# A change to a kernel

A Trainium2 kernel in raw Bass. Each change is traced through the code before it is run; then its result is given, and at the end why.

## The inputs

From the reference program:

~~~python
kernel_name = 'mk_decoder_postln_d1_seqx_r8_d3d1ed'
~~~

The reference program's inputs, by name, type and shape:

~~~text
x: float32 [64, 64, 256]
ctx_2048: float32 [64, 64, 256]
L0_attn_qkv_w: float32 [768, 256]
L0_attn_qkv_b: float32 [768]
L0_attn_out_w: float32 [256, 256]
L0_attn_out_b: float32 [256]
L0_attn_alibi_slopes: float32 [16]
L0_xattn_Wh: float32 [2, 128, 128]
L0_xattn_wg_w: float32 [256, 256]
L0_xattn_wo_w: float32 [256, 256]
L0_xattn_gn_gamma: float32 [256]
L0_xattn_gn_beta: float32 [256]
L0_ffn_gate_w: float32 [64, 256]
L0_ffn_experts_w1: float32 [64, 176, 256]
L0_ffn_experts_w2: float32 [64, 256, 176]
L0_ffn_shared_gate_up: float32 [704, 256]
L0_ffn_shared_down: float32 [256, 352]
~~~

## The kernel

This version passes the check below. Parts that the changes do not touch are left out, as marked.

~~~python
from contextlib import ExitStack
import math
import numpy as np
import concourse.bass as bass
from concourse import mybir
F32 = mybir.dt.float32
BF16 = mybir.dt.bfloat16
I32 = mybir.dt.int32
U32 = mybir.dt.uint32
ACT = mybir.ActivationFunctionType
ALU = mybir.AluOpType
AX = mybir.AxisListType.X
P = 128
B, S, D = 64, 64, 256
T = B * S
NT = T // P
H, HD = 16, 16
VD = HD + 1
RH = 2
E, I, K = 64, 176, 6
IC = I // 2
SH = 2 * I
SC = 3
SE = (0, P, SH - P)
BLOCKS = T * K // P + E
FILL = 4
BW = BLOCKS + 8
WS1, WS2 = 4, 8
ROW = D + 2 * K
NOWHERE = 1 << 20
SPARE = BLOCKS - 1
HUGE = 3e38
CHOSEN = 1 << 16
ORD = NT + 1
ORDER = [8 * m + 2 * g + par for g in range(4) for m in range(2) for par in range(2)]
LN_EPS, GN_EPS = 1e-5, 1e-3
PAGE = ("need", "start", "filled", "beyond", "taken", "base", "place", "moved", "kept", "top")
PER_TILE = {"pt_ready": 2, "pt_evac": 2, "w1_copied": 4, "w2_copied": 4, "h_ready": 2, "gu_ready": 2, "uplace_done": 2, "page_steps": len(PAGE)}
IM = 128
IR = I - IM
IQ = 64
W1 = 2 * (IM + IQ)
UW = W1 + 2 * D
QUAD_CREDIT = {"ux_evac": 4, "silu_done": 5, "y_evac": 6}
CREDIT = 6
def decoder_layer(nc, a, out):
    listd = nc.dram_tensor("expert_rows", ((BLOCKS + 1) * P, ROW), F32, kind="Internal").ap()
    yd = nc.dram_tensor("expert_results", (T * K, D), F32, kind="Internal").ap()
    with ExitStack() as ctx:
        def sb(name, shape, dt=F32):
            return ctx.enter_context(nc.sbuf_tensor(name, shape, dt))
        sems = {}
        def sem(name):
            if name not in sems:
                sems[name] = ctx.enter_context(nc.semaphore(name))
            return sems[name]
        def ev(name, t):
            n = PER_TILE.get(name, 1)
            return sem(name), (t + 1 + CREDIT) * n
        def paged(step, t):
            return sem("page_steps"), (t + CREDIT) * len(PAGE) + PAGE.index(step) + 1
        def clipped(name, t):
            return ev(name, min(t, NT - 1) if isinstance(t, int) else t)
        def half(name, t, h):
            return sem(name), (t + CREDIT) * 2 + h + 1
        def credit(eng, *names):
            for name in names:
                eng.sem_inc(sem(name), QUAD_CREDIT.get(name, CREDIT) * PER_TILE.get(name, 1))
        def drain(lags, ways, since, until=None):
            deep = -(-max(l for l, _ in lags) // ways) * ways
            for s in range(NT + since, NT + (deep if until is None else until)):
                for l, f in lags:
                    if 0 <= s - l < NT:
                        f((s - l) // ways, (s - l) % ways)
        def tiles(eng, lags, ways=2, until=None):
            deep = -(-max(l for l, _ in lags) // ways) * ways
            for s in range(deep):
                for l, f in lags:
                    if s - l >= 0:
                        f((s - l) // ways, (s - l) % ways)
            with eng.Fori(0, (NT - deep) // ways) as i:
                for r in range(ways):
                    for l, f in lags:
                        f(i + (deep + r - l) // ways, (r - l) % ways)
            drain(lags, ways, 0, until)
        def but_last(f):
            def stage(k, u):
                if not (isinstance(k, int) and 2 * k + u == NT - 1):
                    f(k, u)
            return stage
        def expert_of(group, v):
            return (group & (E - 1)) + ((group >> (4 + 2 * v)) & 3) if v else group & (E - 1)
        def quad(name, q):
            return sem(name), q + 1 + QUAD_CREDIT[name]
# ... lines 95 to 97 left out
            def words_of(q):
                return [eng.value_load(table[0:1, bass.ds(q * per + v, 1)], min_val=0, max_val=top - 1) for v in range(per)]
# ... lines 100 to 126 left out
                    def load_ahead(s):
                        for l in ahead:
                            for n in range(s * per, (s + 1) * per):
                                eng.reg_load(ahead[l][n], table[0:1, bass.ds(i * (2 * per) + (deep - l + 2) * per + n, 1)])
# ... lines 131 to 136 left out
        def const(name, src, shape, dt=F32):
            consts[name] = (sb("c_" + name, shape, dt), src)
            return consts[name][0]
# ... lines 140 to 180 left out
        def part(shape):
            n = math.prod(shape)
            flat = arena[:, taken[0]:taken[0] + n]
            taken[0] += n
            names = "abc"[:len(shape)]
            return flat.rearrange(f"p ({' '.join(names)}) -> p {' '.join(names)}", **dict(zip(names[1:], shape[1:])))
# ... lines 187 to 233 left out
        fill, after, offset, need, jump, base, place, current = (
            sb(n, [P, E]) for n in ("fill", "after", "offset", "need", "jump", "base", "place", "current"))
# ... lines 236 to 264 left out
        def carve(count, n):
            i = x_used[0]
            x_used[0] += count * n
            return arena[:, i:i + count * n].rearrange("p (b n) -> p b n", b=count)
# ... lines 269 to 284 left out
        psum = ctx.enter_context(nc.psum_tensor("psum", [P, 8, 512], F32))
        def bank(i, n=2):
            return psum[:, i, 0:n * P].rearrange("p (c n) -> p c n", c=n)
# ... lines 288 to 307 left out
        def rows(t):
            return bass.ds(t * P, P)
        def slot(buf, t):
            names = "bcd"[:len(buf.shape) - 2]
            spaced = " ".join(names)
            return buf[:, bass.ds(t, 1)].rearrange(f"p a {spaced} -> p (a {names[0]}) {' '.join(names[1:])}")
        def load(eng, dst, src, name):
            eng.dma_start(dst, src).then_inc(sem(name), 16)
        def ld(name, k, u, n=1):
            return sem(f"{name}{u}"), 16 * n * (k + 1)
        def stored(name, k, u):
            return sem(f"{name}{u}"), 16 * (k + 1)
        def prime(eng, *names):
            for name in names:
                n = primed[0]
                primed[0] += 1
                eng.dma_start(junk[0:1, n:n + 1], a["ident"][0:1, n:n + 1]).then_inc(sem(name), 16)
        def two(stage):
            return lambda k, u: stage(2 * k + u // 2, u % 2)
# ... lines 327 to 332 left out
        def load_consts(eng, name, wanted):
            for c in wanted:
                eng.dma_start(consts[c][0][:], consts[c][1]).then_inc(sem(name), 16)
        def settle(eng):
            eng.sem_inc(sem("waits_passed"), 1)
        @block.sync
        def _(sp):
            load_consts(sp, "qkv_consts", qkv_consts[0:1])
            for t in range(2):
                load(sp, xt[t][:], a["x_t"][:, t * P:(t + 1) * P].rearrange("(c p) n -> p c n", p=P), f"xt_ld{t}")
            load_consts(sp, "first_consts", first_consts)
            sp.wait_ge(sem("zeroed"), 4)
            def load_a(k, u):
                t = 2 * k + u
                sp.wait_ge(*ev("xnb_done", t - 2))
                load(sp, xn[u][:], a["x"][rows(2 * k + u), :], f"xn_ld{u}")
# ... lines 349 to 355 left out
            def load_b(k, u):
                t = 2 * k + u
                sp.wait_ge(*ev("a_added", t - 2))
                load(sp, cbt[u][:], a["ctx_t"][:, bass.ds(t * P, P)].rearrange("(c p) n -> p c n", p=P), f"cbt_ld{u}")
            tiles(sp, [(0, load_a), (0, fill), (6, load_b)])
            def load_c(k, u):
                t = 4 * k + u
                sp.wait_ge(*ev("zw_ready", t - 4))
                load(sp, cn[u], a["ctx"][rows(t), :], f"cn_ld{u}")
            sp.wait_ge(*ev("s_ready", NT - 1))
            tiles(sp, [(0, load_c)], ways=4)
            prime(sp, "out_st0", "out_st1", "out_st2", "out_st3")
            sp.wait_ge(*ev("zw_ready", NT - 1))
            def load_up(e, i):
                sp.dma_start(ring1[:, i, :], a["w_experts"][bass.ds(e, 1), :, 0:W1].rearrange("a p n -> (a p) n"))\
                  .then_inc(sem("w1_ld"), 16)
            def load_down(e, i):
                sp.dma_start(ring2[:, i, :], a["w_experts"][bass.ds(e, 1), :, W1:UW].rearrange("a p n -> (a p) n"))\
                  .then_inc(sem("w2_ld"), 16)
            def when_free(e, slots, loaded, copied):
                done = sp.value_load(first[0:1, bass.ds(e - slots + 1, 1)], min_val=0, max_val=BLOCKS)
                sp.wait_ge(sem(loaded), 16 * e)
                settle(sp)
                sp.wait_ge(sem(copied), done + 4 * CREDIT)
                settle(sp)
            for e in range(WS2):
                if e:
                    sp.wait_ge(sem("w2_ld"), 16 * e)
                    if e < WS1:
                        sp.wait_ge(sem("w1_ld"), 16 * e)
                if e < WS1:
                    load_up(e, e)
                load_down(e, e)
            sp.wait_ge(sem("tables"), 1)
            for e in range(WS1, WS2 - 1):
                when_free(e, WS1, "w1_ld", "w1_copied")
                load_up(e, e % WS1)
            with sp.Fori(0, (E - WS2) // WS2) as k:
                for i in range(WS2):
                    e = WS2 * k + i + WS2 - 1
                    when_free(e, WS1, "w1_ld", "w1_copied")
                    load_up(e, (i + WS2 - 1) % WS1)
                    when_free(e + 1, WS2, "w2_ld", "w2_copied")
                    load_down(e + 1, i)
            when_free(E - 1, WS1, "w1_ld", "w1_copied")
            load_up(E - 1, (E - 1) % WS1)
            units = sp.value_load(units_n[0:1, 0:1], min_val=T * K // P // 8, max_val=BLOCKS // 8)
            for u in range(2):
                sp.wait_ge(sem(f"y_out{u}"), units * 64 + 16)
                settle(sp)
            def load_e(k, u):
                t = 4 * k + u
                sp.wait_ge(*ev("ln3_sum", t - 4))
                load(sp, y6[u].rearrange("p k n -> p (k n)"),
                     yd.rearrange("(t k) n -> t (k n)", k=K)[rows(t), :], f"y6_ld{u}")
            tiles(sp, [(0, load_e)], ways=4)
        @block.tensor
        def _(pe):
            credit(pe, "qk_ready", "v_ready", "s_ready", "pt_ready", "o_ready", "ot_ready", "r_ready",
                   "xbt_ready", "mxt_ready", "a_added", "zw_ready", "co_ready", "ct_ready",
                   "cr_ready", "x2t_ready", "lg_ready", "gu_ready", "rank_ready", "sd_ready",
                   "ux_ready", "h_ready", "y_ready")
            pe.wait_ge(sem("qkv_consts"), n_qkv)
            def project_v(k, u):
                t = 2 * k + u
                pe.wait_ge(*ld("xt_ld", k, u))
                pe.wait_ge(*ev("v_evac", t - 1))
                pe.wait_ge(*ev("ot_evac", t - 3))
                if isinstance(t, int) and t == 1:
                    pe.wait_ge(sem("first_consts"), n_first)
                    for h in range(RH):
                        m = pe.matmul(ps_ot[:, h, :], wht[:, h, :], wht[:, h, :], start=True, stop=True)
                    m.then_inc(sem("m2_ready"), 1)
                for b in range(2):
                    for c in range(2):
                        for par in range(2):
                            col = 2 * D + par * P
                            q = pe.matmul(ps_v[par * S:(par + 1) * S, b, :], xt[u][:, c, b * S:(b + 1) * S],
                                          wqkv[:, c, col:col + P], start=c == 0, stop=c == 1)
                q.then_inc(sem("v_ready"), 1)
            def project_qk(k, u):
                t = 2 * k + u
                pe.wait_ge(*ev("q_evac", t - 1))
                for m in range(2):
                    for ps, first_col in ((ps_q, 0), (ps_k, D)):
                        for c in range(2):
                            col = first_col + m * P
                            q = pe.matmul(ps[m], wqkv[:, c, col:col + P], xt[u][:, c, :],
                                          start=c == 0, stop=c == 1)
                q.then_inc(sem("qk_ready"), 1)
            def prob_transpose(h):
                def stage(k, u):
                    t = 2 * k + u
                    if h == 0:
                        pe.wait_ge(*ev("exp_done", t))
                    pe.wait_ge(*half("pt_evac", t + h - 1, 1 - h))
                    for g in range(4):
                        g2 = 4 * h + g
                        q = pe.transpose(ps_pt[:, g, :], prob[u][:, 2 * g2:2 * g2 + 2, :]
                                         .rearrange("p a s -> p (a s)"), ident[:])
                    q.then_inc(sem("pt_ready"), 1)
                return stage
            def out_project(k, u):
                t = 2 * k + u
                pe.wait_ge(*ev("ot_evac", t))
                pe.wait_ge(*clipped("s_read", t + 2))
                pe.wait_ge(*ev("ln1_sum", t - 1))
                for c in range(2):
                    q = pe.matmul(ps_r, ot[u][:, c, :], wout[:, c, :], start=c == 0, stop=c == 1)
                q.then_inc(sem("r_ready"), 1)
            def scores(k, u):
                t = 2 * k + u
                pe.wait_ge(*ev("q_evac", t))
                pe.wait_ge(*ev("s_read", t - 1))
                pe.wait_ge(*ev("xbt_evac", t - 5))
                pe.wait_ge(*ev("mxt_evac", t - 6))
                if not isinstance(t, int) or t > 6:
                    pe.wait_ge(*ev("a_kept", t - 7))
                for m in range(2):
                    for g in range(4):
                        for b in range(2):
                            q = pe.matmul(ps_s[b * S:(b + 1) * S, g, m * 2 * S:(m + 1) * 2 * S],
                                          qt[u][32 * g:32 * g + 32, m, b * S:(b + 1) * S],
                                          kt[u][32 * g:32 * g + 32, m, :, b * S:(b + 1) * S],
                                          start=True, stop=True)
                q.then_inc(sem("s_ready"), 1)
            def out_transpose(k, u):
                t = 2 * k + u
                pe.wait_ge(*ev("o_norm", t))
                pe.wait_ge(*clipped("v_evac", t + 2))
                for c in range(2):
                    q = pe.transpose(ps_ot[:, c, :], on[u][:, c * P:(c + 1) * P], ident[:])
                q.then_inc(sem("ot_ready"), 1)
            def attend(k, u):
                t = 2 * k + u
                pe.wait_ge(*ev("pt_evac", t))
                pe.wait_ge(*ev("v_evac", t))
                pe.wait_ge(*ev("o_norm", t - 1))
                for g in range(8):
                    for b in range(2):
                        q = pe.matmul(ps_o[b * S:(b + 1) * S, 2 * VD * g:2 * VD * (g + 1)],
                                      pt[u][:, g, b * S:(b + 1) * S], vbd[u][:, b, 2 * VD * g:2 * VD * (g + 1)],
                                      start=True, stop=True)
                q.then_inc(sem("o_ready"), 1)
            def b_transpose(k, u):
                t = 2 * k + u
                pe.wait_ge(*ev("ln1_done", t))
                pe.wait_ge(*clipped("s_read", t + 4))
                pe.wait_ge(*ev("xbt_evac", t - 1))
                for c in range(2):
                    q = pe.transpose(ps_bt[:, c, :], xb[u][:, c * P:(c + 1) * P], ident[:])
                q.then_inc(sem("xbt_ready"), 1)
            def b_mix(k, u):
                t = 2 * k + u
                pe.wait_ge(*ev("xbt_evac", t))
                pe.wait_ge(*ev("mxt_evac", t - 1))
                if isinstance(t, int) and t == 0:
                    pe.wait_ge(sem("m2_done"), 1)
                for h in range(RH):
                    q = pe.matmul(ps_bm[:, h, :], m2[:, h, :], slot(xtall, t)[:, h, :], start=True, stop=True)
                q.then_inc(sem("mxt_ready"), 1)
            def b_scores(k, u):
                t = 2 * k + u
                pe.wait_ge(*ev("mxt_evac", t))
                pe.wait_ge(*ld("cbt_ld", k, u))
                pe.wait_ge(*clipped("s_read", t + 6))
                pe.wait_ge(*ev("a_kept", t - 1))
                for h in range(RH):
                    for b in range(2):
                        own = slice(b * S, (b + 1) * S)
                        q = pe.matmul(ps_a[own, h, :], cbt[u][:, h, own], mxt[u][:, h, own], start=True, stop=True)
                q.then_inc(sem("a_added"), 1)
            tiles(pe, [(0, project_v), (0, project_qk), (7, b_scores), (5, b_transpose), (1, prob_transpose(0)), (6, b_mix),
                       (3, out_project), (0, scores), (1, prob_transpose(1)), (2, out_transpose), (1, attend)])
            pe.wait_ge(*ev("ln1_sum", NT - 1))
            pe.wait_ge(sem("late_consts"), n_late)
            pe.wait_ge(*ev("a_kept", NT - 1))
            for h in range(RH):
                q = pe.matmul(ps_ad[:, h, :], pair[:], adiag[:, h, :], start=True, stop=True)
            q.then_inc(sem("ad_ready"), 1)
            pe.wait_ge(sem("abd_done"), 2)
            def c_z_gate(k, u):
                t = 4 * k + u
                pe.wait_ge(*ld("cn_ld", k, u))
                pe.wait_ge(*ev("w_evac", t - 1))
                for h in range(RH):
                    q = pe.matmul(ps_z[:, h, :], cn[u][:, h * P:(h + 1) * P], abd[:, h, :], start=True, stop=True)
                for m in range(2):
                    for c in range(2):
                        q = pe.matmul(ps_w[:, m, :], wg[:, c, m * P:(m + 1) * P], slot(xtall, t)[:, c, :],
                                      start=c == 0, stop=c == 1)
                q.then_inc(sem("zw_ready"), 1)
            def c_out(k, u):
                t = 2 * k + u
                pe.wait_ge(*ev("z_evac", t))
                pe.wait_ge(*ev("gn_done", t - 1))
                for h in range(RH):
                    q = pe.matmul(ps_co[:, h * P:(h + 1) * P], zt[u][:, h, :], wh[:, h, :], start=True, stop=True)
                q.then_inc(sem("co_ready"), 1)
            def c_transpose(k, u):
                t = 2 * k + u
                pe.wait_ge(*ev("gn_done", t))
                pe.wait_ge(*ev("yt_done", t - 1))
                for c in range(2):
                    q = pe.transpose(ps_ct[:, c, :], ln["gn", u][5][:, c * P:(c + 1) * P], ident[:])
                q.then_inc(sem("ct_ready"), 1)
            def c_project(k, u):
                t = 2 * k + u
                pe.wait_ge(*ev("gt_done", t))
                pe.wait_ge(*ev("xsh_done", t - 4))
                for c in range(2):
                    q = pe.matmul(ps_cr, gt[u][:, c, :], wo[:, c, :], start=c == 0, stop=c == 1)
                q.then_inc(sem("cr_ready"), 1)
            def x2_transpose(k, u):
                t = 4 * k + u
                pe.wait_ge(*ev("ln2_done", t))
                pe.wait_ge(*ev("x2t_evac", t - 1))
                for c in range(2):
                    q = pe.transpose(ps_x2t[:, c, :], row[u][:, c * P:(c + 1) * P], ident[:])
                q.then_inc(sem("x2t_ready"), 1)
            def router(k, u):
                t = 2 * k + u
                pe.wait_ge(*ev("x2t_evac", t))
                pe.wait_ge(*ev("rank_read", t - 1))
                for c in range(2):
                    q = pe.matmul(ps_lg, x2t[u][:, c, :], wgate[:, c, :], start=c == 0, stop=c == 1)
                q.then_inc(sem("lg_ready"), 1)
            def ranks(k, u):
                t = 2 * k + u
                pe.wait_ge(*ev("mask_done", t))
                for ps, w in ((ps_before, tri), (ps_total, ones)):
                    q = pe.matmul(ps, w[:], chosen[u][:], start=True, stop=True)
                q.then_inc(sem("rank_ready"), 1)
            def shared_up(g):
# ... lines 590 to 604 left out
            def shared_down(k, u):
# ... lines 606 to 611 left out
                q.then_inc(sem("sd_ready"), 1)
            tiles(pe, [(0, c_z_gate), (4, two(ranks)), (2, two(c_project)), (3, x2_transpose), (0, two(c_out)),
                       (1, two(c_transpose)), (3, two(router)), (4, two(but_last(shared_up(0)))), (5, two(shared_down)),
                       (4, two(but_last(shared_up(1))))], 4, until=4)
# ... lines 616 to 629 left out
            pe.matmul(ps_order, ones_f[0:ORD, :], found, start=True, stop=True).then_inc(sem("order_ready"), 1)
            shared_down((NT - 1) // 2, (NT - 1) % 2)
            pe.wait_ge(*ev("xsh_done", NT - 1))
            pe.wait_ge(sem("tables"), 1)
            def b_down(k, u):
                q = 2 * k + u
                pe.wait_ge(*quad("silu_done", q))
                pe.wait_ge(*quad("y_evac", q - 1))
                pe.wait_ge(*ev("w2_copied", q))
                for v in range(4):
                    pe.matmul(ps_uy[:, v, :], uhm[:, 4 * u + v, :], uw[:, 4 * u + v, 2 * (IM + IQ) + D:UW],
                              start=True, stop=False)
                for v in range(4):
                    own = slice(v % 2 * IQ, v % 2 * IQ + IR)
                    m = pe.matmul(ps_uy[:, v, :], uhr[own, 2 * u + v // 2, :], uw[own, 4 * u + v, 2 * (IM + IQ):2 * (IM + IQ) + D],
                                  start=False, stop=True)
                m.then_inc(sem("y_ready"), 1)
            def b_up(k, u):
                q = 2 * k + u
                pe.wait_ge(*quad("ux_evac", q))
                pe.wait_ge(*quad("silu_done", q - 1))
                pe.wait_ge(*ev("w1_copied", q))
                for j in range(2):
                    for c in range(2):
                        for h in range(2):
                            v = 2 * j + h
                            m = pe.matmul(ps_hr[h * IQ:(h + 1) * IQ, j * P:(j + 1) * P],
                                          uw[:, 4 * u + v, c * (IM + IQ) + IM:(c + 1) * (IM + IQ)],
                                          uxt[:, 8 * u + 2 * v + c, :], start=c == 0, stop=c == 1)
                m.then_inc(sem("h_ready"), 1)
                for v in range(4):
                    for c in range(2):
                        m = pe.matmul(ps_hm[:, v * P:(v + 1) * P], uw[:, 4 * u + v, c * (IM + IQ):c * (IM + IQ) + IM],
                                      uxt[:, 8 * u + 2 * v + c, :], start=c == 0, stop=c == 1)
                m.then_inc(sem("h_ready"), 1)
            def b_x_t(k, u):
                q = 2 * k + u
                pe.wait_ge(sem(f"ur_ld{u}"), 64 * (k + 1))
                pe.wait_ge(*quad("ux_evac", q - 1))
                for v in range(4):
                    for c in range(2):
                        m = pe.transpose(ps_ux[:, v // 2, (2 * (v % 2) + c) * P:(2 * (v % 2) + c + 1) * P],
                                         ur[:, 4 * u + v, c * P:(c + 1) * P], ident[:])
                m.then_inc(sem("ux_ready"), 1)
            quads(pe, [(1, b_x_t), (4, b_down), (2, b_up)])
        @block.scalar
        def _(act):
            load_consts(act, "qkv_consts", qkv_consts[1:])
            load_consts(act, "bias_consts", bias_consts)
            act.preload_act_table(ACT.Exp)
            credit(act, "v_evac", "ln1_done", "gn_done", "ln2_done", "ln3_done", "q_evac", "exp_done", "pt_evac", "ot_evac", "xbt_evac", "z_evac", "w_evac", "yt_done",
                   "x2t_evac", "lg_evac", "ntop_done", "wexp_done", "tope_done", "th_done",
                   "silu_done", "y_evac")
            act.wait_ge(sem("qkv_consts"), n_qkv)
            act.activation(bqs[:], bqk[:, 0:2], ACT.Copy, scale=float(HD) ** -0.5).then_inc(sem("bqs_done"), 1)
            act.wait_ge(sem("bqs_done"), 1)
            act.wait_ge(sem("vbd_zeroed"), 6)
            def load_xt(k, u):
                t = 2 * k + u
                if not isinstance(t, int) or t >= 2:
                    act.wait_ge(*ev("qk_ready", t - 2))
                    load(act, xt[u][:], a["x_t"][:, bass.ds(t * P, P)].rearrange("(c p) n -> p c n", p=P), f"xt_ld{u}")
            def norm_apply(name, t, u, src, dst=None):
                act.wait_ge(*ev(name + "_rstd", t))
                _, _, _, _, rs, y = ln[name, u]
                act.activation(y[:] if dst is None else dst, src, ACT.Identity, bias=shift[name, u][1][:],
                               scale=rs[:]).then_inc(sem(name + "_done"), 1)
            def apply1(k, u):
                act.wait_ge(*ev("xb_kept", 2 * k + u - 2))
                act.wait_ge(*ev("xbt_ready", 2 * k + u - 2))
                norm_apply("ln1", 2 * k + u, u, ln["ln1", u][0][:], xb[u][:])
            def q_evac(k, u):
                t = 2 * k + u
                act.wait_ge(*ev("k_evac", t))
                act.wait_ge(*ev("s_ready", t - 2))
                for m in range(2):
                    q = act.activation(qt[u][:, m, :], ps_q[m], ACT.Identity, bias=bqs[:, m:m + 1], scale=float(HD) ** -0.5)
                q.then_inc(sem("q_evac"), 1)
            def exps(k, u):
                t = 2 * k + u
                act.wait_ge(*ev("centred", t))
                act.activation(prob[u][:], prob[u][:], ACT.Exp).then_inc(sem("exp_done"), 1)
            def pt_evac(h):
                def stage(k, u):
                    t = 2 * k + u
                    if h == 0:
                        act.wait_ge(*ev("o_ready", t - 2))
                    act.wait_ge(*half("pt_ready", t, h))
                    act.activation(pt[u][:, 4 * h:4 * h + 4, :], ps_pt, ACT.Copy).then_inc(sem("pt_evac"), 1)
                return stage
            def v_evac(k, u):
                t = 2 * k + u
                act.wait_ge(*ev("v_ready", t))
                act.wait_ge(*ev("o_ready", t - 2))
                if isinstance(t, int) and t == 1:
                    act.wait_ge(sem("first_consts"), n_first)
                    act.wait_ge(sem("m2_ready"), 1)
                    act.activation(m2[:], ps_ot, ACT.Copy).then_inc(sem("m2_done"), 1)
                for par in range(2):
                    own = slice(par * S, (par + 1) * S)
                    q = act.activation(vbd[u][own].rearrange("p b (g a d) -> p b g a d", a=2, d=VD)[:, :, :, par, 0:HD],
                                       ps_v[own].rearrange("p b (g d) -> p b g d", d=HD), ACT.Copy)
                q.then_inc(sem("v_evac"), 1)
            def ot_evac(k, u):
                t = 2 * k + u
                act.wait_ge(*ev("ot_ready", t))
                act.wait_ge(*ev("r_ready", t - 2))
                for c in range(2):
                    q = act.activation(ot[u][:, c, :], ps_ot[:, c, :], ACT.Identity, bias=bv[:, c:c + 1])
                q.then_inc(sem("ot_evac"), 1)
            def xbt_evac(k, u):
                t = 2 * k + u
                act.wait_ge(*ev("xbt_ready", t))
                act.activation(slot(xtall, t), ps_bt, ACT.Copy).then_inc(sem("xbt_evac"), 1)
            tiles(act, [(2, v_evac), (3, exps), (2, q_evac), (7, xbt_evac), (3, pt_evac(0)), (0, load_xt), (6, apply1),
                        (3, pt_evac(1)), (4, ot_evac)])
            act.wait_ge(sem("late_consts"), n_late)
            def z_evac(k, u):
                t = 2 * k + u
                act.wait_ge(*ev("zw_ready", t))
                act.wait_ge(*ev("co_ready", t - 2))
                act.activation(zt[u][:], ps_z, ACT.Copy).then_inc(sem("z_evac"), 1)
            def w_evac(k, u):
                t = 2 * k + u
                act.wait_ge(*ev("zw_ready", t))
                act.wait_ge(*ev("gt_done", t - 2))
                act.activation(wt[u][:], ps_w, ACT.Relu).then_inc(sem("w_evac"), 1)
            def group_apply(k, u):
                t = 2 * k + u
                act.wait_ge(*ev("ct_ready", t - 2))
                act.wait_ge(*ev("pair_done", t))
                act.activation(ln["gn", u][5][:], ps_co, ACT.Identity, bias=pair_sh[u][:, 0:1],
                               scale=pair_rs[u][:, 0:1]).then_inc(sem("gn_done"), 1)
            def apply2(k, u):
                t = 4 * k + u
                act.wait_ge(*ev("scattered", t - 4))
                act.wait_ge(*ev("xsh_done", t - 4))
                act.activation(row[u][:, D + K:ROW], slot(places, t), ACT.Copy)
                act.wait_ge(*ev("pair_done", t + 2))
                own = u % 2
                act.activation(row[u][:, 0:D], ln["ln2", u % 2][0][:], ACT.Identity, bias=pair_sh[own][:, 1:2],
                               scale=pair_rs[own][:, 1:2]).then_inc(sem("ln2_done"), 1)
            def scale_shift(k, u):
                t = 2 * k + u
                act.wait_ge(*ev("ct_ready", t))
                act.wait_ge(*ev("gt_done", t - 2))
                for c in range(2):
                    q = act.activation(yt[u][:, c, :], ps_ct[:, c, :], ACT.Identity, bias=beta[:, c:c + 1],
                                       scale=gamma[:, c:c + 1])
                q.then_inc(sem("yt_done"), 1)
            def x2t_evac(k, u):
                t = 2 * k + u
                act.wait_ge(*ev("x2t_ready", t))
                act.wait_ge(*ev("gu_ready", t - 2))
                act.activation(x2t[u][:], ps_x2t, ACT.Copy).then_inc(sem("x2t_evac"), 1)
            def lg_evac(k, u):
                t = 2 * k + u
                act.wait_ge(*ev("lg_ready", t))
                act.wait_ge(*ev("rest_done", t - 2))
                act.activation(lg[u][:, 0:E], ps_lg, ACT.Copy).then_inc(sem("lg_evac"), 1)
            def top6_negative(k, u):
                t = 2 * k + u
                act.wait_ge(*ev("top_done", t))
                act.wait_ge(*ev("wexp_done", t - 2))
                act.activation(ntop[u][:], top[u][:, 0:1], ACT.Copy, scale=-1.0).then_inc(sem("ntop_done"), 1)
            def w_exp(k, u):
                t = 2 * k + u
                act.wait_ge(*ev("ntop_done", t))
                act.activation(slot(weights, t), top[u][:, 0:K], ACT.Exp, bias=ntop[u][:],
                               accum_out=wsum[:, bass.ds(t, 1)]).then_inc(sem("wexp_done"), 1)
            def top6_float(k, u):
                t = 4 * k + u
                act.wait_ge(*ev("topi_done", t))
                act.activation(row[u][:, D:D + K], topi[u % 2][:, 0:K], ACT.Copy).then_inc(sem("tope_done"), 1)
            def th_g(k, u):
                t = 2 * k + u
                act.wait_ge(*half("gu_ready", t, 0))
                act.wait_ge(*ev("sg_done", t - 2))
                act.activation(th[u], ps_g, ACT.Tanh, scale=0.5).then_inc(sem("th_done"), 1)
            tiles(act, [(3, apply2), (0, two(z_evac)), (1, two(group_apply)), (4, two(top6_negative)), (3, two(x2t_evac)),
                        (4, top6_float), (0, two(w_evac)), (1, two(scale_shift)), (3, two(lg_evac)), (4, two(th_g)),
                        (4, two(w_exp))], ways=4)
# ... lines 812 to 824 left out
            def y_evac(k, u):
                act.wait_ge(*ev("y_ready", 2 * k + u))
                act.wait_ge(sem(f"y_out{u}"), 64 * k + 16)
                act.activation(uy[:, 4 * u:4 * u + 2, :], ps_uy[:, 0:2, :], ACT.Copy)
                act.activation(uy[:, 4 * u + 2:4 * u + 4, :], ps_uy[:, 2:4, :], ACT.Copy).then_inc(sem("y_evac"), 1)
# ... lines 830 to 838 left out
            def apply3(k, u):
                act.wait_ge(*stored("out_st", k, u))
                norm_apply("ln3", 4 * k + u, u, ln["ln3", u][0][:])
            def store_e(k, u):
                t = 4 * k + u
                act.wait_ge(*ev("ln3_done", t))
                act.dma_start(out[rows(t), :], ln["ln3", u][5][:]).then_inc(sem(f"out_st{u}"), 16)
            tiles(act, [(0, apply3), (0, store_e)], ways=4)
            for u in range(4):
                act.wait_ge(sem(f"out_st{u}"), 16 * (NT // 4 + 1))
        @block.gpsimd
        def _(pool):
# ... lines 851 to 874 left out
            def add_bias(k, u):
                t = 2 * k + u
                pool.wait_ge(*ld("xn_ld", k, u))
                pool.wait_ge(*ev("ln1_sum", t - 2))
                pool.tensor_tensor(xnb[u][:], xn[u][:], bout[:], ALU.add).then_inc(sem("xnb_done"), 1)
            tiles(pool, [(0, add_bias), (2, rstd("ln1", 0))])
            pool.wait_ge(sem("filled"), 16 * 2 * NT)
            def pair_rstd(t, u):
# ... lines 883 to 888 left out
            def pair(k, u):
                pair_rstd(4 * k + u, u % 2)
# ... lines 891 to 901 left out
            def scatter_end(k, u):
                pool.wait_ge(sem(f"scatter{u}"), 16 * K * (k + 1))
                pool.sem_inc(sem("scattered"), 1)
            tiles(pool, [(1, pair), (5, scatter), (6, scatter_end)], ways=4)
            pool.wait_ge(sem("tables"), 1)
            def scatter_result(k, u):
# ... lines 908 to 915 left out
            pool.drain()
            tiles(pool, [(0, rstd("ln3", 0, 4))], ways=4)
        @block.vector
        def _(dve):
# ... lines 920 to 929 left out
            dve.memset(sdn[0:32, 2, :], 0.0).then_inc(sem("zeroed"), 1)
            credit(dve, "k_evac", "s_read", "max_done", "centred", "rinv_done", "o_norm", "ln1_sum",
                   "ln1_stat", "ln1_mv", "mxt_evac", "gn_stat", "gn_mv", "gt_done",
                   "ln2_sum", "ln2_stat", "ln2_mv", "top_done", "topi_done",
                   "gn_ve", "ln2_ve", "gn_nm", "ln2_nm", "pair_done", "topm_done", "rest_done", "mask_done", "page_steps",
# ... lines 935 to 943 left out
            def norm_stats(name, t, u, src, ways=2):
                norm_sums(name, t, u, src)
                norm_mean(name, t, u, ways)
            def norm_sums(name, t, u, src):
                dve.bn_stats(ln[name, u][1][:], src).then_inc(sem(name + "_stat"), 1)
            def norm_mean(name, t, u, ways=2):
                _, st, mv, _, _, _ = ln[name, u]
                dve.wait_ge(*ev(name + "_stat", t))
                dve.wait_ge(*ev(name + "_done", t - ways))
                settle(dve)
                dve.bn_aggr(mv[:], st[:]).then_inc(sem(name + "_mv"), 1)
            def o_inverse(k, u):
                t = 2 * k + u
                dve.wait_ge(*ev("o_ready", t))
                dve.wait_ge(*ev("o_norm", t - 2))
                dve.reciprocal(rinv[u][:], ps_o.rearrange("p (h d) -> p h d", d=VD)[:, :, HD]).then_inc(sem("rinv_done"), 1)
            def o_norm(k, u):
                t = 2 * k + u
                dve.wait_ge(*ev("rinv_done", t))
                dve.wait_ge(*ev("ot_ready", t - 2))
                dve.tensor_tensor(on[u][:].rearrange("p (h d) -> p h d", h=H),
                                  ps_o.rearrange("p (h d) -> p h d", d=VD)[:, :, 0:HD],
                                  rinv[u][:].unsqueeze(2).to_broadcast([P, H, HD]), ALU.mult)\
                   .then_inc(sem("o_norm"), 1)
            def k_evac(k, u):
                t = 2 * k + u
                dve.wait_ge(*ev("qk_ready", t))
                dve.wait_ge(*ev("s_ready", t - 2))
                for m in range(2):
                    q = dve.scalar_tensor_tensor(kt[u][:, m, :, :], ps_k[m].unsqueeze(1).to_broadcast([P, 2, P]),
                                                 bqk[:, 2 + m:3 + m], kpar[:].unsqueeze(2).to_broadcast([P, 2, P]),
                                                 ALU.add, ALU.mult)
                q.then_inc(sem("k_evac"), 1)
            def residual1(k, u):
                t = 2 * k + u
                dve.wait_ge(*ev("r_ready", t))
                dve.wait_ge(*ev("xnb_done", t))
                dve.wait_ge(*ev("ln1_done", t - 2))
                dve.tensor_tensor(ln["ln1", u][0][:], ps_r, xnb[u][:], ALU.add).then_inc(sem("ln1_sum"), 1)
            def sums1(k, u):
                t = 2 * k + u
                dve.wait_ge(*ev("ln1_sum", t))
                norm_sums("ln1", t, u, ln["ln1", u][0][:])
            def mean1(k, u):
                norm_mean("ln1", 2 * k + u, u)
            def softmax(k, u):
                t = 2 * k + u
                dve.wait_ge(*ev("s_ready", t))
                dve.wait_ge(*ev("pt_ready", t - 2))
                dve.tensor_tensor(prob[u][:].rearrange("p (g r) s -> p g (r s)", g=4), ps_s,
                                  bias[:].rearrange("p (g r) s -> p g (r s)", g=4), ALU.add)\
                   .then_inc(sem("s_read"), 1)
                dve.wait_ge(*ev("s_read", t))
                dve.tensor_reduce(mx[u][:], prob[u][:], AX, ALU.max).then_inc(sem("max_done"), 1)
                dve.wait_ge(*ev("max_done", t))
                dve.tensor_tensor(prob[u][:], prob[u][:], mx[u][:].unsqueeze(2).to_broadcast([P, H, S]),
                                  ALU.subtract).then_inc(sem("centred"), 1)
            def keep_x1(k, u):
                t = 2 * k + u
                dve.wait_ge(*ev("ln1_done", t))
                dve.tensor_copy(slot(xall, t), xb[u][:]).then_inc(sem("xb_kept"), 1)
            def mxt_evac(k, u):
                t = 2 * k + u
                dve.wait_ge(*ev("mxt_ready", t))
                dve.wait_ge(*ev("a_added", t - 2))
                dve.tensor_copy(mxt[u][:], ps_bm).then_inc(sem("mxt_evac"), 1)
            def keep_a(k, u):
                t = 2 * k + u
                dve.wait_ge(*ev("a_added", t))
                dve.wait_ge(*ev("a_kept", t - 1))
                if isinstance(t, int) and t == 0:
                    dve.memset(adiag[:], 0.0).then_inc(sem("bias_done"), 1)
                    dve.wait_ge(sem("bias_done"), 2)
                dve.tensor_tensor(adiag[:], adiag[:], ps_a, ALU.add).then_inc(sem("a_kept"), 1)
            tiles(dve, [(0, k_evac), (7, keep_a), (6, mxt_evac), (0, softmax), (3, residual1), (1, o_inverse), (3, sums1), (1, o_norm),
                        (3, mean1), (5, keep_x1)])
            dve.wait_ge(sem("late_consts"), n_late)
            dve.wait_ge(sem("ad_ready"), 1)
            dve.tensor_tensor(araw[:], ps_ad, decay[:], ALU.mult).then_inc(sem("araw_done"), 1)
            dve.wait_ge(sem("araw_done"), 1)
            dve.tensor_scalar(afloor[:], araw[:], 1.0, None, ALU.max).then_inc(sem("araw_done"), 1)
            dve.wait_ge(sem("araw_done"), 2)
            for b in range(2):
                half_ = slice(b * S, (b + 1) * S)
                dve.scalar_tensor_tensor(abd[half_, :, half_], araw[half_, :, :], -1.0, afloor[half_, :, :],
                                         ALU.mult, ALU.max)\
                   .then_inc(sem("abd_done"), 1)
            dve.wait_ge(sem("first_consts"), n_first)
            dve.scalar_tensor_tensor(tri[:], ident[:], float(CHOSEN), tri_f[:], ALU.mult, ALU.add).then_inc(sem("zeroed"), 1)
            dve.memset(fill[:], 0.0)
            dve.memset(kept_pages[:], 0.0)
            dve.memset(ones_f[:], 1.0)
            for u in range(2):
                dve.memset(lg[u][:, E:E + 2], HUGE)
                dve.memset(topm[u][:, K:8], HUGE)
                dve.memset(pair_ve[u][:], 1.0)
                dve.memset(pair_nm[u][:], 0.0)
            dve.memset(pages[1][:], float((E - 1) * P))
            dve.tensor_scalar(current[:], iota_e[:, 0:E], float(P), None, ALU.mult).then_inc(sem("pages_begun"), 1)
            dve.wait_ge(sem("pages_begun"), 1)
            dve.wait_ge(sem("zeroed"), 5)
            def pair_in(name, col, ahead):
                def stage(k, u):
                    t = 4 * k + u
                    own = (u + ahead) % 2
                    mv = ln[name, u % 2][2]
                    dve.wait_ge(*ev(name + "_mv", t))
                    dve.wait_ge(*ev("pair_pow", t + ahead - 2))
                    dve.tensor_scalar(pair_ve[own][:, col:col + 1], mv[:, 1:2], (GN_EPS, LN_EPS)[col], None, ALU.add)\
                       .then_inc(sem(name + "_ve"), 1)
                    dve.wait_ge(*ev("pair_done", t + ahead - 2))
                    dve.tensor_scalar(pair_nm[own][:, col:col + 1], mv[:, 0:1], -1.0, None, ALU.mult)\
                       .then_inc(sem(name + "_nm"), 1)
                return stage
            def pair_product(t, u):
                dve.wait_ge(*clipped("gn_nm", t))
                dve.wait_ge(*ev("ln2_nm", t - 2))
                dve.wait_ge(*ev("pair_pow", t))
                dve.tensor_tensor(pair_sh[u][:], pair_nm[u][:], pair_rs[u][:], ALU.mult).then_inc(sem("pair_done"), 1)
            def pair_shift(k, u):
                pair_product(4 * k + u, u % 2)
            def group_sums(k, u):
                t = 2 * k + u
                dve.wait_ge(*ev("co_ready", t))
                norm_sums("gn", t, u, ps_co)
            def group_mean(k, u):
                norm_mean("gn", 2 * k + u, u)
            def gated(k, u):
                t = 2 * k + u
                dve.wait_ge(*ev("yt_done", t))
                dve.wait_ge(*ev("w_evac", t))
                dve.wait_ge(*ev("cr_ready", t - 2))
                dve.tensor_tensor(gt[u][:], yt[u][:], wt[u][:], ALU.mult).then_inc(sem("gt_done"), 1)
            def residual2(k, u):
                t = 2 * k + u
                r = ln["ln2", u][0]
                dve.wait_ge(*ev("cr_ready", t))
                dve.wait_ge(*ev("ln2_done", t - 2))
                dve.tensor_tensor(r[:], ps_cr, slot(xall, t), ALU.add).then_inc(sem("ln2_sum"), 1)
            def sums2(k, u):
                t = 2 * k + u
                dve.wait_ge(*ev("ln2_sum", t))
                norm_sums("ln2", t, u, ln["ln2", u][0][:])
            def mean2(k, u):
                norm_mean("ln2", 2 * k + u, u)
            def top6(k, u):
                t = 2 * k + u
                dve.wait_ge(*ev("lg_evac", t))
                dve.wait_ge(*ev("wexp_done", t - 2))
                settle(dve)
                dve.max(top[u][:], lg[u][:, 0:E]).then_inc(sem("top_done"), 1)
            def top6_only(k, u):
                t = 2 * k + u
                dve.wait_ge(*ev("top_done", t))
                dve.tensor_copy(topm[u][:, 0:K], top[u][:, 0:K]).then_inc(sem("topm_done"), 1)
            def top6_index(k, u):
                t = 2 * k + u
                dve.wait_ge(*ev("top_done", t))
                settle(dve)
                dve.max_index(topi[u][:], top[u][:], lg[u][:, 0:E]).then_inc(sem("topi_done"), 1)
            def top6_out(k, u):
                t = 2 * k + u
                dve.wait_ge(*ev("topm_done", t))
                settle(dve)
                dve.match_replace(rest[u][:], topm[u][:], lg[u][:], -HUGE).then_inc(sem("rest_done"), 1)
            def top6_mask(k, u):
                t = 2 * k + u
                dve.wait_ge(*ev("rest_done", t))
                dve.wait_ge(*ev("rank_ready", t - 2))
                dve.tensor_scalar(chosen[u][:], rest[u][:, 0:E], -HUGE / 2, None, ALU.is_le).then_inc(sem("mask_done"), 1)
            def page_offsets(k, u):
                t = 2 * k + u
                dve.wait_ge(*ev("rank_ready", t))
                dve.wait_ge(*paged("filled", t - 1))
                dve.tensor_tensor(offset[:], ps_before, fill[:], ALU.add)
                dve.tensor_tensor(after[:], ps_total, fill[:], ALU.add).then_inc(sem("rank_read"), 1)
            def page_need(k, u):
                dve.wait_ge(*ev("rank_read", 2 * k + u))
                dve.tensor_scalar(need[:], after[:], float(P), float(P), ALU.is_gt, ALU.mult).then_inc(sem("page_steps"), 1)
            def page_start(k, u):
                t = 2 * k + u
                dve.wait_ge(*paged("need", t))
                dve.tensor_tensor_scan(pages[u][:], ones_f[:], need[:], pages[1 - u][:, E - 1:E], ALU.mult, ALU.add)                   .then_inc(sem("page_steps"), 1)
            def page_filled(k, u):
                dve.tensor_tensor(fill[:], after[:], need[:], ALU.subtract).then_inc(sem("page_steps"), 1)
            def page_beyond(k, u):
                if isinstance(k, int) and NT - 3 <= 2 * k + u <= NT - 2:
                    pair_product(2 * k + u + 3, (u + 1) % 2)
                dve.wait_ge(*paged("start", 2 * k + u))
                dve.scalar_tensor_tensor(jump[:], offset[:], float(CHOSEN + P), pages[u][:], ALU.is_ge, ALU.mult)                   .then_inc(sem("page_steps"), 1)
            def page_taken(k, u):
                t = 2 * k + u
                dve.scalar_tensor_tensor(taken_now[:], after[:], float(P), pages[u][:], ALU.is_gt, ALU.mult)\
                   .then_inc(sem("page_steps"), 1)
            def page_base(k, u):
                t = 2 * k + u
                dve.wait_ge(*paged("beyond", t))
                dve.scalar_tensor_tensor(base[:], current[:], float(P), jump[:], ALU.add, ALU.max).then_inc(sem("page_steps"), 1)
            def page_place(k, u):
                dve.wait_ge(*paged("base", 2 * k + u))
                dve.tensor_tensor(place[:], offset[:], base[:], ALU.add).then_inc(sem("page_steps"), 1)
            def page_moved(k, u):
                t = 2 * k + u
                dve.wait_ge(*paged("taken", t))
                dve.tensor_tensor(current[:], current[:], taken_now[:], ALU.max).then_inc(sem("page_steps"), 1)
            def page_kept(k, u):
                t = 2 * k + u
                dve.wait_ge(*paged("taken", t))
                dve.scalar_tensor_tensor(kept_pages[:], taken_now[:], ident[:, bass.ds(t, 1)], kept_pages[:], ALU.mult, ALU.add)\
                   .then_inc(sem("page_steps"), 1)
            def page_top(k, u):
                dve.wait_ge(*paged("place", 2 * k + u))
                settle(dve)
                dve.max(top_place[:], place[:]).then_inc(sem("page_steps"), 1)
            def destinations(k, u):
                t = 4 * k + u
                dve.wait_ge(*paged("top", t))
                dve.wait_ge(*ev("scattered", t - 4))
                dve.tensor_scalar(dest[u][:], top_place[:, 0:K], float(-CHOSEN - P), None, ALU.add).then_inc(sem("dest_done"), 1)
            def shared_gate(k, u):
                t = 2 * k + u
                dve.wait_ge(*ev("th_done", t))
                dve.wait_ge(*ev("sh_done", t - 2))
                dve.scalar_tensor_tensor(sg[u], th[u], 1.0, ps_g, ALU.add, ALU.mult).then_inc(sem("sg_done"), 1)
# ... lines 1168 to 1173 left out
            def add_shared(k, u):
                t = 4 * k + u
                dve.wait_ge(*ev("sd_ready", t))
                dve.wait_ge(*ev("ln2_done", t))
                dve.tensor_tensor(slot(xall, t), ps_sd, row[u][:, 0:D], ALU.add).then_inc(sem("xsh_done"), 1)
            tiles(dve, [(1, pair_shift), (6, add_shared), (5, two(shared_gate)), (4, two(page_offsets)),
                        (4, two(page_need)), (4, two(page_start)), (5, two(shared_mul)), (4, two(page_filled)),
                        (4, two(page_beyond)), (4, two(page_taken)), (2, two(residual2)), (4, two(page_base)),
# ... lines 1182 to 1187 left out
            def done(q):
                steps[0] += 1
                q.then_inc(sem("tab"), 1)
                dve.wait_ge(sem("tab"), steps[0])
# ... lines 1192 to 1272 left out
            def copy_up_later(k, u, group):
                if not (u == 0 and isinstance(k, int) and k == 0):
                    copy_up(k, u, group)
# ... lines 1276 to 1283 left out
            def place_sum(k, u):
                q = 2 * k + u
                dve.wait_ge(*ev("uplace_done", q))
                dve.wait_ge(*ev("udest_done", q - 2))
                dve.tensor_reduce(uplace_s[u][:], uplace[:], AX, ALU.add).then_inc(sem("uplaces_done"), 1)
            def place_int(k, u):
                dve.wait_ge(*ev("uplaces_done", 2 * k + u))
                dve.wait_ge(sem(f"y_out{u}"), 64 * k + 16)
                dve.tensor_scalar(udest[u][:], uplace_s[u][:], float(NOWHERE), None, ALU.add)\
                   .then_inc(sem("udest_done"), 1)
            quads(dve, [(3, copy_down), (2, place_sum), (1, ux_evac), (1, place_match), (1, place_mul), (1, copy_up_later),
                        (3, place_int)], (copy_up_later,), packed)
            def add_slot(j):
                def stage(k, u):
                    t = 4 * k + u
                    r = ln["ln3", u][0]
                    if j == 0:
                        dve.wait_ge(*ld("y6_ld", k, u))
                        dve.wait_ge(*ev("ln3_done", t - 4))
                    else:
# ... lines 1304 to 1309 left out
            def sums3(k, u):
                dve.wait_ge(*ev("ln3_sum", 4 * k + u))
                norm_sums("ln3", 4 * k + u, u, ln["ln3", u][0][:])
            def mean3(k, u):
                norm_mean("ln3", 4 * k + u, u, 4)
            tiles(dve, [(2, sums3), (0, add_slot(0)), (1, add_slot(3)), (2, mean3), (0, add_slot(1)), (1, add_slot(4)),
                        (0, add_slot(2)), (1, add_slot(5))], ways=4)
def _shape_constants():
# ... lines 1318 to 1324 left out
    dec_t = np.tile(dec.transpose(2, 0, 1), (2, 1, 1))
# ... lines 1326 to 1339 left out
def kernel(x, ctx_2048, L0_attn_qkv_w, L0_attn_qkv_b, L0_attn_out_w, L0_attn_out_b, L0_attn_alibi_slopes,
# ... lines 1341 to 1376 left out
    aps = {n: nc.dram_tensor("in_" + n, v.shape, F32, kind="ExternalInput").ap() for n, v in arrays.items()}
    out = nc.dram_tensor("out_rows", (T, D), F32, kind="ExternalOutput").ap()
# ... lines 1379 to 1382 left out
~~~

## The check

Each version is built for the chip and then run in the instruction-level simulator with its race detector on. The run must end, and the outputs must be finite and agree with the reference within bounds. A version can fail by a data race, a semaphore race, a deadlock, NaN or inf, wrong values, a read of memory that it has not written, or a refusal by the build. The simulator fills memory that was never written with NaN and refuses most reads of bytes that still belong to an earlier tile.

## Change 1, to the kernel above

~~~diff
--- before.py
+++ after.py
@@ -418,7 +418,6 @@
             pe.wait_ge(sem("qkv_consts"), n_qkv)
             def project_v(k, u):
                 t = 2 * k + u
-                pe.wait_ge(*ld("xt_ld", k, u))
                 pe.wait_ge(*ev("v_evac", t - 1))
                 pe.wait_ge(*ev("ot_evac", t - 3))
                 if isinstance(t, int) and t == 1:
@@ -435,6 +434,7 @@
                 q.then_inc(sem("v_ready"), 1)
             def project_qk(k, u):
                 t = 2 * k + u
+                pe.wait_ge(*ld("xt_ld", k, u))
                 pe.wait_ge(*ev("q_evac", t - 1))
                 for m in range(2):
                     for ps, first_col in ((ps_q, 0), (ps_k, D)):
@@ -525,8 +525,8 @@
                         own = slice(b * S, (b + 1) * S)
                         q = pe.matmul(ps_a[own, h, :], cbt[u][:, h, own], mxt[u][:, h, own], start=True, stop=True)
                 q.then_inc(sem("a_added"), 1)
-            tiles(pe, [(0, project_v), (0, project_qk), (7, b_scores), (5, b_transpose), (1, prob_transpose(0)), (6, b_mix),
-                       (3, out_project), (0, scores), (1, prob_transpose(1)), (2, out_transpose), (1, attend)])
+            tiles(pe, [(1, project_v), (8, b_scores), (6, b_transpose), (7, b_mix), (2, prob_transpose(0)), (4, out_project),
+                       (1, scores), (2, prob_transpose(1)), (3, out_transpose), (0, project_qk), (2, attend)])
             pe.wait_ge(*ev("ln1_sum", NT - 1))
             pe.wait_ge(sem("late_consts"), n_late)
             pe.wait_ge(*ev("a_kept", NT - 1))
@@ -687,7 +687,7 @@
             def load_xt(k, u):
                 t = 2 * k + u
                 if not isinstance(t, int) or t >= 2:
-                    act.wait_ge(*ev("qk_ready", t - 2))
+                    act.wait_ge(*ev("v_ready", t - 2))
                     load(act, xt[u][:], a["x_t"][:, bass.ds(t * P, P)].rearrange("(c p) n -> p c n", p=P), f"xt_ld{u}")
             def norm_apply(name, t, u, src, dst=None):
                 act.wait_ge(*ev(name + "_rstd", t))
@@ -741,7 +741,7 @@
                 t = 2 * k + u
                 act.wait_ge(*ev("xbt_ready", t))
                 act.activation(slot(xtall, t), ps_bt, ACT.Copy).then_inc(sem("xbt_evac"), 1)
-            tiles(act, [(2, v_evac), (3, exps), (2, q_evac), (7, xbt_evac), (3, pt_evac(0)), (0, load_xt), (6, apply1),
+            tiles(act, [(3, exps), (2, v_evac), (2, q_evac), (7, xbt_evac), (3, pt_evac(0)), (0, load_xt), (6, apply1),
                         (3, pt_evac(1)), (4, ot_evac)])
             act.wait_ge(sem("late_consts"), n_late)
             def z_evac(k, u):
@@ -1015,8 +1015,8 @@
                     dve.memset(adiag[:], 0.0).then_inc(sem("bias_done"), 1)
                     dve.wait_ge(sem("bias_done"), 2)
                 dve.tensor_tensor(adiag[:], adiag[:], ps_a, ALU.add).then_inc(sem("a_kept"), 1)
-            tiles(dve, [(0, k_evac), (7, keep_a), (6, mxt_evac), (0, softmax), (3, residual1), (1, o_inverse), (3, sums1), (1, o_norm),
-                        (3, mean1), (5, keep_x1)])
+            tiles(dve, [(1, softmax), (0, k_evac), (4, residual1), (2, o_inverse), (8, keep_a), (4, sums1), (2, o_norm), (7, mxt_evac),
+                        (4, mean1), (6, keep_x1)])
             dve.wait_ge(sem("late_consts"), n_late)
             dve.wait_ge(sem("ad_ready"), 1)
             dve.tensor_tensor(araw[:], ps_ad, decay[:], ALU.mult).then_inc(sem("araw_done"), 1)
~~~

### Trace

**Step 1. The diff, hunk by hunk.**
- `project_v` loses its `xt_ld` wait.
- `project_qk` gains that wait, covering `xt[u]`.
- PE list: `project_qk` keeps lag 0 and moves near the end. Every other stage gains one lag: `project_v` 1, `scores` 1, `out_project` 4, `b_transpose` 6, `b_mix` 7, `b_scores` 8.
- `load_xt` waits for `v_ready` of t-2 instead of `qk_ready`.
- ACT list: `exps` moves ahead of `v_evac`, lags kept.
- DVE list: `softmax` has lag 1 and comes first, then `k_evac` 0, `residual1` 4, `o_inverse` 2, `keep_a` 8, `sums1` 4, `o_norm` 2, `mxt_evac` 7, `mean1` 4, `keep_x1` 6.

**Step 2. Loop shape.** NT is 64·64/128 = 32. `deep` is 8 for lags 7 and 8 alike. The prologue runs s = 0..7, the Fori makes 12 trips of two steps, and `drain` runs s = 32..39. The last `keep_a` is t = 31 at s = 39, so every tile is covered.

**Step 3. Is `xt` loaded before `project_v` reads it?** `project_qk(t)` waits for `16*(k+1)` at PE step t, and `project_v(t)` follows on the same queue at step t+1. For t = 0 the wait is for 16. For t = 16 (k = 8) it is for 144, and for t = 31 (k = 15) it is for 256. Closed by the moved `pe.wait_ge(*ld("xt_ld", k, u))`.

**Step 4. Can `load_xt` overwrite `xt` too early?** It waits for `v_ready` of t-2. `project_v(t-2)` is issued after `project_qk(t-2)`, and the Trainium skill's TensorE page says matmuls complete in program order, so both readers have finished. The load for t increments `xt_ld{u}` only after the PE passed the wait for t-2, so the count is not ambiguous.

**Step 5. Do the PE's shared-memory waits still name the right tiles?** `project_v(s-1)` waits for `ot_evac` of s-4, the transpose issued in step s-1. `out_project(s-4)` waits for `s_read` of s-2, the latest preceding scores. `b_transpose(s-6)` and `b_scores(s-8)` also name s-2. These distances hold. The bank map is left out and is not guessed at.

**Step 6. Does ACT block?** At ACT step s, `exps(s-3)` needs `centred(s-3)`, from DVE step s-2. `v_evac(s-2)` needs `v_ready(s-2)`, from PE step s-1. `ot_evac(s-4)` needs `ot_ready(s-4)`, also from PE step s-1. None of these needs a later PE step, so moving `exps` forward creates no cycle by itself.

**Step 7. Does the new DVE order agree with what `scores` waits for?** `scores(t)` runs at PE step t+1 and waits `pe.wait_ge(*ev("mxt_evac", t - 6))`. `mxt_evac(t-6)` has lag 7, so it stands in DVE step t+1. The same DVE step begins with `softmax(t)`, whose first line is `dve.wait_ge(*ev("s_ready", t))`, the increment that `scores(t)` makes. So is the copy that releases `scores(t)` queued behind an instruction that needs `scores(t)`?

Numbers for t = 6:
- PE step 7 issues `b_mix(0)`, then reaches `scores(6)`, waiting for `mxt_evac` ≥ (0+1+6)·1 = 7.
- `credit(dve, ..., "mxt_evac", ...)` supplies 6. The seventh increment comes only from `mxt_evac(0)`.
- `mxt_evac(0)` first appears in DVE step 7, after `softmax(6)`.
- `softmax(6)` waits for `s_ready` ≥ 13. Credit 6 plus `scores(0)` to `scores(5)` gives 12.
- DVE waits for PE and PE waits for DVE. The VectorE queue is strict FIFO on the skill's PSUM page, so `mxt_evac(0)` cannot pass the blocked wait.

For t = 5 the wait is for 6, which the credit meets, so the cycle first closes at t = 6.

**Step 8. In the former order, was this open?** There `mxt_evac(t-6)` stood in DVE step t ahead of `softmax(t)`, and `b_mix(t-6)` stood ahead of `scores(t)` on the PE, so the release arrived first. The order of those two DVE stages is what changed.

**Step 9. The sister wait.** `scores(7)` waits for `a_kept` of 0, and `keep_a(0)` stands in DVE step 8 behind `softmax(7)`. This is a second cycle of the same form, masked by the first.

**Step 10. The remaining releases.** `xbt_evac(t-5)` is on ACT at step t+2, behind `exps(t-1)`, `v_evac(t)` and `q_evac(t)`, whose producers precede `scores(t)`. It does not block. `residual1(s-4)` follows `softmax(s-1)` on DVE, and `out_project(s-3)` waits for its `ln1_sum` before the next `scores`.

**Step 11. Weighing.** The `xt` reordering and the tile distances hold. The cycle between `scores(6)` and `softmax(6)` is in the prologue, has no timing dependence and comes before any output. The forecast is a hang in the first phase.

Verdict before the run: it deadlocks (chance of passing: 2 in 100).

### Result

The version deadlocked.

~~~text
DeadlockException: Deadlock detected!
simulate(): machine quiescent with 42 timeline(s) still parked — deadlock:
  core 0 I-1348: parked on SemWait { wait: SyncWait { sync_type: semaphore, id: 160, ant_name: Some("mxt_evac"), wait_mode: sem_ge_imm, wait_value: Some(7), wait_reg: None }, receive_overhead_ns: 29 }
  core 0 I-3336: parked on SemWait { wait: SyncWait { sync_type: semaphore, id: 138, ant_name: Some("pt_ready"), wait_mode: sem_ge_reg, wait_value: None, wait_reg: Some("Activation_tmp_3333") }, receive_overhead_ns: 8 }
[cut]
~~~

## Trying a fix

Step 7 found it: I-1348 is `scores(6)` parked on `mxt_evac` ≥ 7 behind `softmax(6)`. Step 9 holds for `a_kept`. Both releases must precede the next `softmax`; `keep_a` placed last at lag 7 also keeps t = 0 an integer, which its `memset` needs.

~~~diff
--- before.py
+++ after.py
@@ -1016,6 +1016,6 @@
                     dve.wait_ge(sem("bias_done"), 2)
                 dve.tensor_tensor(adiag[:], adiag[:], ps_a, ALU.add).then_inc(sem("a_kept"), 1)
-            tiles(dve, [(1, softmax), (0, k_evac), (4, residual1), (2, o_inverse), (8, keep_a), (4, sums1), (2, o_norm), (7, mxt_evac),
-                        (4, mean1), (6, keep_x1)])
+            tiles(dve, [(7, mxt_evac), (1, softmax), (0, k_evac), (4, residual1), (2, o_inverse), (4, sums1), (2, o_norm),
+                        (4, mean1), (6, keep_x1), (7, keep_a)])
             dve.wait_ge(sem("late_consts"), n_late)
             dve.wait_ge(sem("ad_ready"), 1)
~~~

`mxt_evac(0)` now precedes `softmax(6)`, and `keep_a(0)` precedes `softmax(7)`. Lag 8 would put `keep_a(0)` in the Fori, where t is no integer and the `memset` of `adiag` is never issued; that hidden fault closes too. `keep_a(s-7)` waits for PE step s+1, whose `b_scores` needs nothing later from DVE. The left-out bank map and `fill` remain the risk, and a smaller one than the faults removed. Chance of passing: 84 in 100.

The patched version passed the check.

The pass bears out the new stage order with the `xt`, PE and ACT hunks kept; no run tested a hunk or the `adiag` argument alone, and the patched version was not run on a chip. The patch cures the fault. It gives up the placement of `mxt_evac` and `keep_a` behind the next `softmax`, which now queues behind both.

## Why change 1 failed

The rule comes from the code's waits and the strict FIFO order of the VectorE queue: a release must stand ahead of a wait that depends on it. Before the change `mxt_evac` and `keep_a` stood before `softmax` in the list. The skill's hang page lists unsatisfiable semaphore waits as a hang cause, so a chip would hang too (not run).

The trace in hindsight. The forecast was right, and by the true cause. Step 7 decided it, and its counts hold against the code and the message. Step 9's second cycle is sound but masked in this run; the patched version does not have it, since `keep_a` at the end of the list with lag 7 comes before the next `softmax`. Step 2 counts the tiles correctly but does not ask whether a first tile with a special case still falls in the prologue, which is where `keep_a(0)` issues its `memset`. The passing run, which keeps the moved `xt_ld` and `v_ready` waits and the ACT order, agrees with steps 3, 4 and 6 as far as the check goes. Step 5 left the unseen bank map open and the verdict did not rest on it.

To carry over. When stages of a software pipeline are re-lagged and reordered, place each release and each blocking wait by engine step and list position for the same tile. A release that one run of a producer needs must not be queued behind a wait for that same run on an in-order engine. Check too that a first tile handled only when its index is a plain integer still falls in the unrolled prologue.
